# A change to a kernel

A Trainium2 kernel in Tile. Each change is traced through the code before it is run; then its result is given, and at the end why.

## The inputs

From the reference program:

~~~python
kernel_name = 'mk_flamingo_gated_d4_seqx_r8_4bab1d'
~~~

The reference program's inputs, by name, type and shape:

~~~text
x: float32 [16, 128, 128]
ctx_1024: float32 [16, 128, 128]
itok_SxS2_0_2016: int32 [128, 128]
g_xattn: float32 [4]
g_ffn: float32 [4]
L0_xattn_Wg: float32 [128, 8]
L0_xattn_bg: float32 [8]
L0_xattn_W1: float32 [8, 128, 512]
L0_xattn_b1: float32 [8, 512]
L0_xattn_W2: float32 [8, 512, 128]
L0_xattn_b2: float32 [8, 128]
L0_ffn_w1: float32 [512, 128]
L0_ffn_b1: float32 [512]
L0_ffn_w2: float32 [128, 512]
L0_ffn_b2: float32 [128]
L1_xattn_Wq: float32 [128, 128]
L1_xattn_Wk: float32 [128, 128]
L1_xattn_Wv: float32 [128, 128]
L1_xattn_Wo: float32 [128, 128]
L1_ffn_sel_w: float32 [1024, 128]
L1_ffn_sel_b: float32 [1024]
L1_ffn_comp_w: float32 [8, 128, 128]
L1_ffn_comp_b: float32 [8, 128]
L2_xattn_igate_w: float32 [8, 384]
L2_xattn_igate_b: float32 [8]
L2_xattn_fgate_w: float32 [8, 384]
L2_xattn_fgate_b: float32 [8]
L2_xattn_rpe: float32 [2017, 128]
L2_xattn_ln_w: float32 [128]
L2_xattn_ln_b: float32 [128]
L2_ffn_router_w: float32 [8, 128]
L2_ffn_w1: float32 [8, 128, 512]
L2_ffn_b1: float32 [8, 512]
L2_ffn_w2: float32 [8, 512, 128]
L2_ffn_b2: float32 [8, 128]
L3_xattn_Wq: float32 [128, 128]
L3_xattn_Wk: float32 [128, 128]
L3_xattn_Wv: float32 [128, 128]
L3_xattn_gru_wi: float32 [384, 128]
L3_xattn_gru_wh: float32 [384, 128]
L3_xattn_gru_bi: float32 [384]
L3_xattn_gru_bh: float32 [384]
L3_xattn_slot_norm_w: float32 [128]
L3_xattn_input_norm_w: float32 [128]
L3_ffn_W1: float32 [512, 128]
L3_ffn_b1: float32 [512]
L3_ffn_W2: float32 [128, 512]
L3_ffn_b2: float32 [128]
~~~

## The kernel

This version passes the check below. Parts that the changes do not touch are left out, as marked.

~~~python
from contextlib import ExitStack
import concourse.bass as bass
import concourse.tile as tile
from concourse import mybir
from concourse.masks import make_identity
from concourse._compat import with_exitstack
F32 = mybir.dt.float32
BF16 = mybir.dt.bfloat16
F16 = mybir.dt.float16
FP8 = mybir.dt.float8e4
I32 = mybir.dt.int32
U32 = mybir.dt.uint32
AF = mybir.ActivationFunctionType
ALU = mybir.AluOpType
AX = mybir.AxisListType
P = 128
NB = 16
NJ = 4
BJ = NB // NJ
N = BJ * P
NE = 8
NF = 4
class Kernel:
    def __init__(self, ctx, tc, a):
        self.tc, self.nc, self.a = tc, tc.nc, a
        pool = lambda name, bufs, **kw: ctx.enter_context(tc.tile_pool(name=name, bufs=bufs, **kw))
        self.const = pool("const", 1)
        self.wts = pool("weights", 1)
        self.work = pool("work", 2)
        self.small = pool("small", 3)
        self.psum_stack = ctx.enter_context(ExitStack())
        self.banks(mm=4, tr=2, acc=2)
        self.dram = pool("dram", 1, space=bass.MemoryType.DRAM)
        self.turn = 0
        self.positions_stack = ctx.enter_context(ExitStack())
        self.positions = self.positions_stack.enter_context(tc.tile_pool(name="positions", bufs=1, side="right"))
    def banks(self, **bufs):
        self.bufs = bufs
        self.psum_stack.close()
        self.psum = self.psum_stack.enter_context(self.tc.tile_pool(name="psum", bufs=1, space=bass.MemoryType.PSUM))
    def ps(self, tag):
        tag = tag if tag in self.bufs else "bank"
        return self.psum.tile([P, 512], F32, tag=tag, name=f"ps_{tag}", bufs=self.bufs[tag])
    def w2k(self, name):
        return self.work.tile([P, 512], F32, tag="w2k", name=name, bufs=13)
    def sq(self, name, dtype=F32):
        return self.small.tile([P, P], dtype, tag="sq", name=name, bufs=14)
    def sm(self, shape, name, dtype=F32, bufs=None):
        return self.small.tile(list(shape), dtype, tag=name, name=name, bufs=bufs)
    def copy(self, out, in_):
        self.turn ^= 1
        if self.turn:
            self.nc.scalar.copy(out, in_)
        else:
            self.nc.vector.tensor_copy(out, in_)
    def mm(self, out, lhsT, rhs, start=True, stop=True):
        self.nc.tensor.matmul(out, lhsT, rhs, start=start, stop=stop)
    def transpose(self, out, in_):
        n = in_.shape[0]
        self.nc.tensor.transpose(out, in_, self.ident[:n, :n])
    def load(self, name, shape, pattern=None, tag=None, **kw):
        t = self.wts.tile(list(shape), F32, tag=tag or name, name=f"sb_{name}")
        src = self.a[name]
        if pattern:
            src = src.rearrange(pattern, **kw)
        self.nc.sync.dma_start(out=t, in_=src)
        return t
    def load_rows(self, name, n, tag=None):
        t = self.wts.tile([P, n], F32, tag=tag or name, name=f"sb_{name}")
        self.nc.sync.dma_start(out=t, in_=self.a[name].partition_broadcast(P))
        return t
    def constants(self):
        nc, const = self.nc, self.const
        self.ident = const.tile([P, P], F32, name="ident")
        make_identity(nc, self.ident)
        self.ones = const.tile([P, P], F32, name="ones")
        nc.vector.memset(self.ones, 1.0)
        self.tri = const.tile([P, P], F32, name="tri")
        nc.gpsimd.affine_select(
            out=self.tri, in_=self.ones, pattern=[[1, P]], compare_op=ALU.is_ge, fill=0.0, base=0,
            channel_multiplier=-1,
        )
        self.hm8x4 = self.head_mask(8, 4)
        self.hm16x8 = self.head_mask(16, 8)
        self.half = const.tile([P, 2], F32, name="half")
        nc.gpsimd.affine_select(
            out=self.half[:, 0:1], in_=self.ones[:, 0:1], pattern=[[0, 1]], compare_op=ALU.is_ge, fill=0.0,
            base=63, channel_multiplier=-1,
        )
        nc.gpsimd.affine_select(
            out=self.half[:, 1:2], in_=self.ones[:, 0:1], pattern=[[0, 1]], compare_op=ALU.is_ge, fill=0.0,
            base=-64, channel_multiplier=1,
        )
        self.iota = const.tile([P, P], F32, name="iota")
        nc.gpsimd.iota(self.iota, pattern=[[1, P]], base=0, channel_multiplier=0, allow_small_or_imprecise_dtypes=True)
        self.desc8 = const.tile([P, 8], F32, name="desc8")
# ... lines 97 to 99 left out
    def head_mask(self, width, n):
        nc = self.nc
        every = self.const.tile([P, P // width], F32, name=f"every{width}x{n}")
# ... lines 103 to 110 left out
        mask = self.const.tile([P, n], F32, name=f"mask{width}x{n}")
        nc.vector.tensor_reduce(mask, every.rearrange("p (g h) -> p h g", h=n), AX.X, ALU.add)
        return mask
    def neg_half(self, pool, n):
        t = pool.tile([P, n], F32, name="neg_half")
        self.nc.gpsimd.memset(t, -0.5)
        return t
    def layernorm(self, j, keep=None, twice=False, pow=None):
        nc = self.nc
        st = self.sm([P, BJ, 6], "ln_st")
        mv = self.sm([P, BJ, 2], "ln_mv")
        for i in range(BJ):
            nc.vector.bn_stats(st[:, i, :], self.x[:, BJ * j + i, :])
            nc.vector.bn_aggr(mv[:, i, :], st[:, i, :])
        rs = self.sm([P, BJ], "ln_rs")
        if pow is None:
            self.rsqrt(rs, mv[:, :, 1], 1e-5)
        else:
            nc.vector.tensor_scalar(rs, mv[:, :, 1], 1e-5, None, ALU.add)
            nc.gpsimd.tensor_tensor(rs, rs, pow, ALU.pow)
        xn = keep if keep is not None else self.w2k("xn").rearrange("p (b d) -> p b d", b=BJ)
        for i in range(BJ):
            nc.vector.tensor_scalar(
                xn[:, i, :], self.x[:, BJ * j + i, :], mv[:, i, 0:1], rs[:, i : i + 1], ALU.subtract, ALU.mult
            )
        pt = self.ps("tr")
        for i in range(BJ):
            self.transpose(pt[:, i * P : (i + 1) * P], xn[:, i, :])
        if twice:
            nc.scalar.activation(self.chunk(self.xnT, j), pt, AF.Copy, scale=2.0)
        else:
            self.copy(self.chunk(self.xnT, j), pt)
        return xn
    def normed_rows(self, j, half):
# ... lines 145 to 153 left out
        xn = self.w2k("xn").rearrange("p (b d) -> p b d", b=BJ)
        done = [
            nc.vector.tensor_scalar(
                xn[:, i, :], self.x[:, BJ * j + i, :], mv[:, i, 0:1], rs[:, i : i + 1], ALU.subtract, ALU.mult
            )
            for i in range(BJ)
        ]
        return xn, done[1::2]
    def behind(self, dma, after):
        self.tc.add_manual_dep(
            dma.ins, after.ins.name,
            mybir.DependencyInfo(mybir.DependencyClass.Sync, mybir.DependencyReason.SCHED_ONLY),
            reason="gathers are spread",
        )
    def rsqrt(self, out, in_, eps):
        nc = self.nc
        nc.vector.tensor_scalar(out, in_, eps, None, ALU.add)
        nc.scalar.activation(out, out, AF.Sqrt)
        nc.vector.reciprocal(out, out)
    def chunk(self, t, j):
        return t[:, BJ * j : BJ * (j + 1), :].rearrange("p b t -> p (b t)")
    def add(self, b, out, gate):
        self.nc.vector.scalar_tensor_tensor(
            self.x[:, b, :], out, self.gate[:, gate : gate + 1], self.x[:, b, :], ALU.mult, ALU.add
        )
    def add_chunk(self, j, out, gate):
        x = self.chunk(self.x, j)
        self.nc.vector.scalar_tensor_tensor(x, out, self.gate[:, gate : gate + 1], x, ALU.mult, ALU.add)
def bc(ap, shape):
    return ap.to_broadcast(list(shape))
def pipeline(n, *stages):
    kept = {}
    for t in range(n + max(lag for _, lag in stages)):
        for s, (fn, lag) in enumerate(stages):
            u = t - lag
            if 0 <= u < n:
                kept[u, s] = fn(u, kept.pop((u, s - 1))) if s else fn(u)
def l0_xattn(k):
    nc = k.nc
    NBLK = 2 * NB + NE - 1
    M = 1.5 * 2.0**23
    wg = k.load("L0_xattn_Wg", [P, NE])
    bg = k.load_rows("L0_xattn_bg", NE)
    b2 = k.wts.tile([P, NE, P], F32, name="l0_b2")
# ... lines 198 to 200 left out
    along = k.const.tile([P, P], BF16, name="l0_along")
    nc.vector.tensor_copy(along, k.iota)
    down = k.const.tile([P, 1], F32, name="l0_down")
    nc.gpsimd.iota(down, pattern=[[0, 1]], base=0, channel_multiplier=1, allow_small_or_imprecise_dtypes=True)
    on = k.const.tile([P, NE, NB], F32, name="l0_on")
    nc.vector.memset(on, 1.0)
    nc.vector.memset(on[:, :, 0:1], 0.0)
    rows_d = k.dram.tile([NB * P, P], F32, name="l0_rows_d")
    for j in range(NJ):
        xn, done = k.normed_rows(j, half)
        for d in done:
            k.gather(d)
        nc.sync.dma_start(out=rows_d[N * j : N * (j + 1)].rearrange("(b t) d -> t b d", b=BJ), in_=xn)
    lg = k.ps("mm")[:, : NB * NE].rearrange("p (b e) -> p b e", b=NB)
# ... lines 215 to 219 left out
    at = k.sq("l0_at", U32).rearrange("p (b e) -> p b e", b=NB)
    for b in range(NB):
        nc.vector.max(best[:, b, :], sc[:, b, :])
        nc.vector.max_index(at[:, b, :], best[:, b, :], sc[:, b, :])
    atf = k.sm([P, NB, 2], "l0_atf", bufs=1)
    nc.vector.tensor_copy(atf, at[:, :, 0:2])
    hot = k.w2k("l0_hot")[:, : 2 * P].rearrange("p (b i e) -> p b i e", b=NB, i=2)
    nc.vector.tensor_tensor(
        hot, bc(k.iota[:, 0:NE].unsqueeze(1).unsqueeze(1), [P, NB, 2, NE]), bc(atf.unsqueeze(3), [P, NB, 2, NE]),
        ALU.is_equal,
    )
    both = k.sq("l0_both")
    nc.vector.tensor_add(both.rearrange("p (b e) -> p b e", b=NB), hot[:, :, 0, :], hot[:, :, 1, :])
    pc, pa = k.ps("acc")[:, :P], k.ps("acc")[:, :P]
    k.mm(pa, k.ones, both)
    k.mm(pc, k.tri, both)
    by_e = lambda t: t.rearrange("p (b e) -> p e b", b=NB)
    base = k.sm([P, NE, NB], "l0_base", bufs=1)
    nc.vector.tensor_copy(base, by_e(pa))
    upto = k.sm([P, NE, NB], "l0_upto", bufs=1)
    nc.vector.tensor_tensor_scan(
        upto.rearrange("p e b -> p (e b)"), on.rearrange("p e b -> p (e b)"), base.rearrange("p e b -> p (e b)"), 0.0,
        ALU.mult, ALU.add,
    )
    nc.vector.tensor_sub(base, upto, base)
    blocks, ends = k.sm([P, NE], "l0_blocks", bufs=1), k.sm([P, NE], "l0_ends", bufs=1)
    nc.vector.tensor_scalar(blocks, upto[:, :, NB - 1], 1.0 / P, 63.5 / P, ALU.mult, ALU.add)
    nc.vector.tensor_scalar(blocks, blocks, M, None, ALU.add)
    nc.vector.tensor_scalar(blocks, blocks, -M, None, ALU.add)
    nc.vector.tensor_tensor_scan(ends, k.ones[:, 0:NE], blocks, 0.0, ALU.mult, ALU.add)
    nc.vector.tensor_sub(blocks, ends, blocks)
    nc.vector.tensor_scalar(blocks, blocks, float(P), -1.0, ALU.mult, ALU.add)
    nc.vector.tensor_tensor(base, base, bc(blocks.unsqueeze(2), [P, NE, NB]), ALU.add)
    place = k.sq("l0_place")
    nc.vector.tensor_tensor(by_e(place), by_e(pc), base, ALU.add)
    picked = k.w2k("l0_picked")[:, : 2 * P].rearrange("p (b i e) -> p b i e", b=NB, i=2)
    nc.vector.tensor_tensor(
        picked, hot, bc(place.rearrange("p (b e) -> p b e", b=NB).unsqueeze(2), [P, NB, 2, NE]), ALU.mult
    )
    row = k.sm([P, 2 * NB], "l0_row", bufs=1)
    nc.vector.tensor_reduce(row, picked.rearrange("p b i e -> p (b i) e"), AX.X, ALU.add)
    block, off = k.sm([P, 2 * NB], "l0_block", bufs=1), k.sm([P, 2 * NB], "l0_off", bufs=1)
    nc.vector.tensor_scalar(block, row, 1.0 / P, -63.5 / P, ALU.mult, ALU.add)
    nc.vector.tensor_scalar(block, block, M, None, ALU.add)
    nc.vector.tensor_scalar(block, block, -M, None, ALU.add)
    nc.vector.scalar_tensor_tensor(off, block, -float(P), row, ALU.mult, ALU.add)
    blockb = k.sm([P, 2 * NB], "l0_blockb", BF16, bufs=1)
    nc.vector.tensor_copy(blockb, block)
    of = k.work.tile([P, 2 * NB, 2, NBLK], BF16, tag="l0_of", name="l0_of", bufs=1)
    nc.vector.tensor_tensor(
        of[:, :, 1], bc(along[:, 0:NBLK].unsqueeze(1), [P, 2 * NB, NBLK]), bc(blockb.unsqueeze(2), [P, 2 * NB, NBLK]),
        ALU.is_equal,
    )
    for i in range(2):
        nc.vector.tensor_tensor(
            of[:, i::2, 0], of[:, i::2, 1], bc(along[:, 0:NB].unsqueeze(2), [P, NB, NBLK]), ALU.mult
        )
    nc.vector.tensor_scalar(of[:, :, 1], of[:, :, 1], down, None, ALU.mult)
    pn = k.ps("mm")[: 2 * NBLK, :P]
    for n in range(2 * NB):
        if n % NB == 0:
            os = k.work.tile([P, NB, P], BF16, tag="w4k", name="l0_o", bufs=3)
        done = nc.vector.tensor_scalar(os[:, n % NB, :], along, off[:, n : n + 1], None, ALU.is_equal)
        k.mm(pn, of[:, n].rearrange("p c n -> p (c n)"), os[:, n % NB, :], start=n == 0, stop=n == 2 * NB - 1)
        if n % 4 == 3:
            k.gather(done)
    tokT = k.sq("l0_tokT")[: 2 * NBLK, :]
    nc.vector.tensor_copy(tokT, pn)
    pt = k.ps("tr")[:, : 2 * NBLK]
    k.transpose(pt, tokT)
    tok2 = k.sm([P, NBLK], "l0_tok2", bufs=1)
    nc.vector.tensor_scalar(tok2, pt[:, 0:NBLK], float(P), None, ALU.mult)
    tok = k.sm([P, NBLK], "l0_tok", I32, bufs=1)
    nc.vector.tensor_tensor(tok, tok2, pt[:, NBLK:], ALU.add)
    ended = k.w2k("l0_ended")[:, : NBLK * NE].rearrange("p (n e) -> p n e", e=NE)
    nc.vector.tensor_tensor(
        ended, bc(k.iota[:, 0:NBLK].unsqueeze(2), [P, NBLK, NE]), bc(ends.unsqueeze(1), [P, NBLK, NE]), ALU.is_ge
    )
    whose = k.sm([P, NBLK], "l0_whose", bufs=1)
    nc.vector.tensor_reduce(whose, ended, AX.X, ALU.add)
    expert = k.sm([P, NBLK], "l0_expert", I32, bufs=1)
    nc.vector.tensor_scalar(expert, whose, float(NE - 1), None, ALU.min)
    k.l0_rows = rows = k.sm([P, 2 * NB], "l0_rows", I32, bufs=1)
    nc.vector.tensor_copy(rows, row)
    w = k.sm([P, NB, 2], "l0_w", bufs=1)
    k.l0_w = w
    nc.vector.tensor_tensor(w, best[:, :, 0:2], bc(best[:, :, 0:1], [P, NB, 2]), ALU.subtract)
    nc.scalar.activation(w, w, AF.Exp)
    den = k.sm([P, NB], "l0_den", bufs=1)
    nc.vector.tensor_reduce(den, w, AX.X, ALU.add)
    nc.vector.reciprocal(den, den)
    nc.vector.tensor_scalar(den, den, k.gate[:, 0:1], None, ALU.mult)
    nc.vector.tensor_tensor(w, w, bc(den.unsqueeze(2), [P, NB, 2]), ALU.mult)
    DEPTH = 7
    w1 = k.wts.tile([P, DEPTH, 512 + NF], F32, tag="w16a", name="l0_w1")
    known = "clamped to the number of experts on the chip"
    numbers = []
    STEP = 13
    for n in range(0, NBLK, STEP):
        _, v = nc.values_load_multi_w_load_instructions(
            expert[0:1, n : n + STEP], [mybir.EngineType.SP, mybir.EngineType.Activation, mybir.EngineType.DVE],
# ... lines 321 to 324 left out
    out_d = k.dram.tile([NBLK * P, P], F32, name="l0_out_d")
    k.l0_out_d = out_d
    def fetched(n):
        xs = k.small.tile([P, P], F32, tag="l0_xs", name="l0_xs", bufs=4)
        nc.gpsimd.indirect_dma_start(
            out=xs, out_offset=None, in_=rows_d,
            in_offset=bass.IndirectOffsetOnAxis(ap=tok[:, n : n + 1].bitcast(U32), axis=0),
        )
        first = w1[:, n % DEPTH, :]
        nc.sync.dma_start(
            out=first, in_=k.a["L0_xattn_w1b"][bass.ds(numbers[n], 1)].rearrange("e p f -> (e p) f")
        )
        return xs, first
    def turned(n, args):
        xs, first = args
        pt = k.ps("tr")[:, :P]
        k.transpose(pt, xs)
        xT = k.sq("l0_xT")
        nc.scalar.copy(xT, pt)
        second = k.w2k("l0_w2")
        nc.scalar.copy(second, w2[:, bass.ds(numbers[n], 1), :].rearrange("p e f -> p (e f)"))
        return xT, first, second
    def hidden(n, args):
        xT, first, second = args
        ph, h = k.ps("mm"), k.w2k("l0_h")
        for f in range(NF):
            cols = slice(f * P, (f + 1) * P)
            k.mm(ph[:, cols], first[:, cols], xT)
        for f in range(NF):
            cols = slice(f * P, (f + 1) * P)
            bias = first[:, 512 + f : 513 + f]
            if f:
                nc.vector.tensor_scalar(h[:, cols], ph[:, cols], bias, 0.0, ALU.add, ALU.max)
            else:
                nc.scalar.activation(h[:, cols], ph[:, cols], AF.Relu, bias=bias)
        return h, second
    def output(n, args):
        h, second = args
        py = k.ps("acc")[:, :P]
        for f in range(NF):
            cols = slice(f * P, (f + 1) * P)
            k.mm(py, h[:, cols], second[:, cols], start=f == 0, stop=f == NF - 1)
        y = k.sq("l0_y")
        done = nc.vector.tensor_tensor(
            y, py, b2[:, bass.ds(numbers[n], 1), :].rearrange("p e d -> p (e d)"), ALU.add
        )
        nc.sync.dma_start(out=out_d[n * P : (n + 1) * P], in_=y)
        if n % 3 == 2:
            k.gather(done)
    pipeline(NBLK, (fetched, 0), (turned, 4), (hidden, 5), (output, 6))
def l0_returned(k, b):
    nc = k.nc
    for i in range(2):
        y = k.small.tile([P, P], F32, tag="l0_xs", name="l0_back", bufs=4)
        dma = nc.gpsimd.indirect_dma_start(
            out=y, out_offset=None, in_=k.l0_out_d,
            in_offset=bass.IndirectOffsetOnAxis(ap=k.l0_rows[:, 2 * b + i : 2 * b + i + 1].bitcast(U32), axis=0),
        )
        if len(k.l0_added) > 1:
            k.behind(dma, k.l0_added[-2])
        k.l0_added.append(
            nc.vector.scalar_tensor_tensor(
                k.x[:, b, :], y, k.l0_w[:, b, i : i + 1], k.x[:, b, :], ALU.mult, ALU.add
            )
        )
def l0_ffn(k):
    nc = k.nc
    w1 = k.load("L0_ffn_w1T", [P, 512], tag="ffn_w1")
    b1 = k.load("L0_ffn_b1T", [P, NF])
    w2 = k.load("L0_ffn_w2T", [P, NF, P], "(c p) d -> p c d", tag="ffn_w2", p=P)
    b2 = k.load_rows("L0_ffn_b2", P, tag="ffn_b2")
    wq, bq = k.wts.tile([P, NF, P], FP8, name="l0_wq"), k.wts.tile([P, P], F16, name="l0_bq")
    nc.vector.tensor_copy(wq, w2, saturate=False)
    nc.vector.tensor_copy(bq, b2)
    k.l0_added = []
    for b in range(BJ):
        l0_returned(k, b)
    def hidden(j):
        k.layernorm(j)
        hq = k.work.tile([P, NF, N], FP8, tag="w4k", name="l0f_q", bufs=3)
        for f in range(NF):
            ph = k.ps("mm")
            k.mm(ph, w1[:, f * P : (f + 1) * P], k.chunk(k.xnT, j))
            nc.scalar.activation(hq[:, f, :], ph, AF.Relu, bias=b1[:, f : f + 1], saturate=False)
            if j + 1 < NJ:
                l0_returned(k, BJ * (j + 1) + f)
            if j and f % 2:
                turn_positions(k, 2 * (j - 1) + f // 2)
        return hq
    def output(j, hq):
        py = k.ps("acc")
        for i in range(BJ):
            for f in range(NF):
                k.mm(
                    py[:, i * P : (i + 1) * P], hq[:, f, i * P : (i + 1) * P], wq[:, f, :],
                    start=f == 0, stop=f == NF - 1,
                )
        y = k.work.tile([P, N], F16, tag="w2k", name="l0f_y", bufs=13)
        nc.vector.tensor_tensor(
            y.rearrange("p (b d) -> p b d", b=BJ), py.rearrange("p (b d) -> p b d", b=BJ),
            bc(bq.unsqueeze(1), [P, BJ, P]), ALU.add,
        )
        k.add_chunk(j, y, 4)
    pipeline(NJ, (hidden, 0), (output, 1))
def l1_xattn(k):
    nc = k.nc
    k.banks(bank=8)
    H, DH, G = 16, 8, 4
    scale = DH**-0.5
    wq, wk, wv, wo = (k.load(f"L1_xattn_W{n}T", [P, P], tag=f"W{n}") for n in "qkvo")
    by_h = lambda t: t.rearrange("p (h s) -> p h s", h=4)
    neg = k.const.tile([P, 4], F32, name="l1_neg")
    nc.gpsimd.memset(neg, -1.0)
    for g in range(G):
        rows = neg[32 * g : 32 * g + 32, :]
        nc.gpsimd.affine_select(
            out=rows, in_=rows, pattern=[[-2, 4]], compare_op=ALU.is_ge, fill=0.0, base=0, channel_multiplier=1
        )
        nc.gpsimd.affine_select(
            out=rows, in_=rows, pattern=[[2, 4]], compare_op=ALU.is_ge, fill=0.0, base=1, channel_multiplier=-1
        )
    odd = k.const.tile([P, P], F32, name="l1_odd")
    nc.vector.tensor_reduce(
        odd[:, 0:1], k.ident.rearrange("p (n c) -> p c n", c=2)[:, 0:1, :], AX.X, ALU.add
    )
    sel = k.const.tile([P, P], F32, name="l1_sel")
    nc.vector.tensor_copy(sel[:, 0:64], bc(odd[:, 0:1], [P, 64]))
    nc.vector.tensor_scalar(sel[:, 64:P], sel[:, 0:64], -1.0, 1.0, ALU.mult, ALU.add)
    tops = [k.const.tile([P, P], F32, name=f"l1_top{n}") for n in range(3)]
    for t in tops:
        nc.vector.memset(t, 0.0)
    two = k.wts.tile([P, 2, BJ, H, 32], F32, tag="w16b", name="l1_v")
    vs = [two[:, n] for n in range(2)]
    for v in vs:
        nc.gpsimd.memset(v, 0.0)
        nc.gpsimd.memset(v[0:64, :, :, DH : DH + 1], 1.0)
        nc.gpsimd.memset(v[64:P, :, :, 2 * DH + 1 : 2 * DH + 2], 1.0)
    qkT = {}
    def project(j):
        k.layernorm(j)
        qkT[j] = (k.w2k("l1_qT"), k.w2k("l1_kT"))
        for out, w, src in zip(qkT[j], (wq, wk), (k.xnT, k.ctxT)):
            pq = k.ps("mm")
            k.mm(pq, w, k.chunk(src, j))
            nc.scalar.copy(out, pq)
    def project_values(j):
        pv = k.ps("mm")
        for i in range(BJ):
            k.mm(pv[:, i * P : (i + 1) * P], k.ctxT[:, BJ * j + i, :], wv)
        pv4 = pv.rearrange("p (b h d) -> p b h d", b=BJ, h=H)
        nc.scalar.copy(vs[j % 2][0:64, :, :, 0:DH], pv4[0:64])
        nc.scalar.activation(vs[j % 2][64:P, :, :, DH + 1 : 2 * DH + 1], pv4[64:P], AF.Copy, scale=2.0)
    def masked(b):
        j, i = divmod(b, BJ)
        out = []
        for name, src in zip(("l1_qz", "l1_kz"), qkT[j]):
            z = k.w2k(name)
            nc.gpsimd.tensor_tensor(
                by_h(z), bc(src[:, i * P : (i + 1) * P].unsqueeze(1), [P, 4, P]), bc(k.hm8x4.unsqueeze(2), [P, 4, P]),
                ALU.mult,
            )
            out.append(z)
        return out
    def queries(b):
        if b == 0:
            project(0)
            project_values(0)
        if b % BJ == 2 and b // BJ + 1 < NJ:
            project(b // BJ + 1)
        if b % BJ == 3 and b // BJ + 1 < NJ:
            project_values(b // BJ + 1)
        return masked(b)
    def maxima(b, qk):
        qz, kz = qk
        j, i = divmod(b, BJ)
        top = tops[b % 3]
        ss = [k.ps("mm") for _ in range(G)]
        for g in range(G):
            rows = slice(32 * g, 32 * g + 32)
            k.mm(ss[g], qkT[j][0][rows, i * P : (i + 1) * P], kz[rows, :])
        for g in range(G):
            done = nc.vector.tensor_reduce(
                top[:, 32 * g : 32 * g + 8], ss[g].rearrange("p (n s) -> p n s", n=8), AX.X, ALU.max
            )
        k.gather(done)
        return qz, top
    def turned(b, qt):
        qz, top = qt
        pt = k.ps("tr")[:, :P]
        k.transpose(pt, top)
        t = k.sq("l1_topT")
        nc.scalar.copy(t, pt)
        mz = k.w2k("l1_mz")
        nc.gpsimd.tensor_tensor(
            by_h(mz), bc(t.unsqueeze(1), [P, 4, P]), bc(neg.unsqueeze(2), [P, 4, P]), ALU.mult
        )
        return qz, mz
    def weights(b, qm):
        qz, mz = qm
        j, i = divmod(b, BJ)
        ss = [k.ps("mm") for _ in range(G)]
        for n in range(2):
            for g in range(G):
                rows = slice(32 * g, 32 * g + 32)
                if n == 0:
                    k.mm(ss[g], qkT[j][1][rows, i * P : (i + 1) * P], qz[rows, :], stop=False)
                else:
                    k.mm(ss[g], sel[rows, :], mz[rows, :], start=False)
        out = []
        for g in range(G):
            a = k.w2k("l1_a")
            nc.scalar.activation(a, ss[g], AF.Exp, scale=scale)
            out.append(a)
        return out
    def values(b, ws):
        j, i = divmod(b, BJ)
        po = k.ps("acc")
        for g in range(G):
            for h in range(4):
                k.mm(
                    po[32 * h : 32 * h + 32, g * P : (g + 1) * P], vs[j % 2][:, i, 4 * g + h, :],
                    ws[g][:, h * P : (h + 1) * P],
                )
        oT = k.w2k("l1_oT")
        nc.scalar.copy(oT, po)
        return oT
    def normed(b, oT):
        pt = k.ps("tr")
        for g in range(G):
            k.transpose(pt[:, g * P : (g + 1) * P], oT[:, g * P : (g + 1) * P])
        o = pt.rearrange("p (h w) -> p h w", w=32)[:, :, 0 : 2 * (DH + 1)].rearrange("p h (c d) -> p c h d", c=2)
# ... lines 556 to 558 left out
        for c in range(2):
            done = nc.vector.tensor_tensor(
                y[:, c * P : (c + 1) * P].rearrange("p (h d) -> p h d", h=H), o[:, c, :, 0:DH],
                bc(r[:, c].unsqueeze(2), [P, H, DH]), ALU.mult,
            )
        k.gather(done)
        return y
    def output(b, y):
        pt = k.ps("tr")[:, :P]
        for c in range(2):
            k.mm(pt, y[:, c * P : (c + 1) * P], k.ident, start=c == 0, stop=c == 1)
        yT = k.sq("l1_yT")
        nc.scalar.copy(yT, pt)
        return yT
    def projected(b, yT):
        pz = k.ps("acc")[:, :P]
        k.mm(pz, yT, wo)
        k.add(b, pz, 1)
    state = {}
    stages = [
        (queries, 0), (maxima, 1), (weights, 2), (values, 3), (normed, 4), (projected, 6), (output, 5), (turned, 1)
    ]
    after = {
        maxima: queries, turned: maxima, weights: turned, values: weights, normed: values, output: normed,
        projected: output,
    }
    for t in range(NB + 6):
        for fn, lag in stages:
            b = t - lag
            if 0 <= b < NB:
                args = (state.pop((after[fn], b)),) if fn in after else ()
                state[fn, b] = fn(b, *args)
def l1_ffn(k):
    nc = k.nc
    C = 8
    w = k.wts.tile([P, 2, C, P], F32, tag="w16a", name="l1f_w")
# ... lines 595 to 598 left out
    places = [
        k.wts.tile([P, C, N], F32, tag="w16b", name="l1f_odd"),
# ... lines 601 to 603 left out
    def logits(j, c):
        if c == 0:
            tops[j] = k.w2k("l1f_top")
        l, top = places[j % 2][:, c, :], tops[j]
        pl = k.ps("mm")
        k.mm(pl, sw[:, c, :], k.chunk(k.xnT, j))
        nc.scalar.activation(l, pl, AF.Identity, bias=sb[:, c : c + 1])
        if c == 0:
            done = nc.vector.tensor_scalar(top, pl, sb[:, c : c + 1], None, ALU.add)
        else:
            done = nc.vector.scalar_tensor_tensor(top, pl, sb[:, c : c + 1], top, ALU.add, ALU.max)
        k.gather(done)
    def chosen(j, c):
        d = places[j % 2][:, c, :]
        nc.gpsimd.tensor_tensor(d, d, tops[j], ALU.subtract)
        es[c] = e = k.w2k("l1f_e")
        nc.scalar.activation(e, d, AF.Exp)
        pc = k.ps("mm")
        k.mm(pc, cw[:, c, :], k.chunk(k.xnT, j))
        nc.scalar.activation(pc, pc, AF.Identity, bias=cb[:, c : c + 1])
        if c < C - 1:
            nc.vector.copy_predicated(pc, d.bitcast(U32), bests[j])
        bests[j] = pc
        if c % 2 == 0:
            nc.gpsimd.tensor_tensor(e, e, es[c + 1], ALU.add)
            if c == C - 2:
                tots[j] = k.ps("acc")
            k.mm(tots[j], k.ident, e, start=c == C - 2, stop=c == 0)
    def finished(j):
        r, f = k.w2k("l1f_r"), k.w2k("l1f_f")
        nc.vector.reciprocal(r, tots[j])
        nc.vector.tensor_scalar(f, r, -1.0, 1.0, ALU.mult, ALU.add)
        nc.gpsimd.tensor_tensor(f, f, r, ALU.add)
        y = k.w2k("l1f_y")
        nc.vector.tensor_tensor(y, bests[j], f, ALU.mult)
        return y
    def output(j, y):
        pt = k.ps("tr")
        for i in range(BJ):
            k.transpose(pt[:, i * P : (i + 1) * P], y[:, i * P : (i + 1) * P])
        k.add_chunk(j, pt, 5)
    k.layernorm(0)
    ys = {}
    for j in range(NJ + 1):
        for c in range(C):
            if j < NJ:
                logits(j, c)
            if j:
                chosen(j - 1, C - 1 - c)
            n, now = divmod(C * j + c - 3, 3)
            if 0 <= n <= P // 8 - 6 and not now:
                turn_positions(k, n + 6)
            if c == 3 and j + 1 < NJ:
                k.layernorm(j + 1)
            if c == 3 and j > 1:
                output(j - 2, ys.pop(j - 2))
        if j:
            ys[j - 1] = finished(j - 1)
    output(NJ - 1, ys.pop(NJ - 1))
    k.banks(mm=4, tr=2, acc=2)
def gather_positions(k):
    nc = k.nc
    G = P // 2 + 1
    at = k.const.tile([P, G], I32, name="itokT")
    nc.gpsimd.dma_start(out=at, in_=k.a["itokT"])
    k.pe = k.positions.tile([P, P, P], F32, name="pe")
    k.gathers = list(range(G))
    def gather(after):
        if k.gathers:
            g = k.gathers.pop(0)
            dma = nc.gpsimd.indirect_dma_start(
                out=k.pe[:, g if g < G - 1 else P - 1, :], out_offset=None, in_=k.a["L2_xattn_rpe"],
                in_offset=bass.IndirectOffsetOnAxis(ap=at[:, g : g + 1].bitcast(U32), axis=0),
            )
            k.behind(dma, after)
    k.gather = gather
def turn_positions(k, n):
    at = k.pe[:, 4 * n : 4 * n + 4, :] if n < P // 8 else k.pe[:, P - 1 : P, :]
    pt = k.ps("tr")
    width = at.shape[1] * P
    for i in range(at.shape[1]):
        k.transpose(pt[:, i * P : (i + 1) * P], at[:, i, :])
    k.nc.scalar.activation(at.rearrange("p v d -> p (v d)"), pt[:, :width], AF.Copy, scale=4.0)
def l2_xattn(k):
    nc = k.nc
    H, DH, G = 8, 16, 4
    gw = k.wts.tile([P, 3, 2 * H], F32, tag="l2_gw", name="l2_gw")
    gb = k.wts.tile([P, 2 * H], F32, tag="l2_gb", name="l2_gb")
    for n, gate in enumerate(("igate", "fgate")):
        cols = slice(n * H, n * H + H)
        nc.sync.dma_start(out=gw[:, :, cols], in_=k.a[f"L2_xattn_{gate}_wT"].rearrange("(c p) h -> p c h", p=P))
        nc.sync.dma_start(out=gb[:, cols], in_=k.a[f"L2_xattn_{gate}_b"].partition_broadcast(P))
    lnw = k.load_rows("L2_xattn_ln_w", P)
    lnb = k.load_rows("L2_xattn_ln_b", P)
    nc.gpsimd.tensor_scalar(lnw, lnw, 1.0, k.gate[:, 2:3], ALU.add, ALU.mult)
    nc.gpsimd.tensor_scalar(lnb, lnb, k.gate[:, 2:3], None, ALU.mult)
    half = k.neg_half(k.positions, 2 * H)
    own = k.positions.tile([P, 2], F32, name="l2_own")
# ... lines 702 to 707 left out
    nc.vector.tensor_add(centre, centre, k.ident)
    for j in range(NJ):
        k.layernorm(j, pow=half[:, :BJ])
    vx = k.wts.tile([P, NB, H, 32], F32, tag="w16b", name="l2_vx")
    nc.gpsimd.memset(vx[:, :, :, DH:], 0.0)
    nc.gpsimd.memset(vx[:, :, :, DH : DH + 1], 1.0)
    def centred(j):
        pv = k.ps("acc")
        for i in range(BJ):
            k.mm(pv[:, i * P : (i + 1) * P], k.ctxT[:, BJ * j + i, :], centre)
        nc.scalar.copy(
            vx[:, BJ * j : BJ * (j + 1), :, 0:DH].rearrange("p b h d -> p (b h) d"),
            pv.rearrange("p (n d) -> p n d", d=DH),
        )
    sq = k.sq
    g, low = sq("l2_g"), sq("l2_low")
    gm_d = k.dram.tile([P, P], F32, name="l2_gm_d")
# ... lines 725 to 769 left out
    quarter = k.positions.tile([P, H], F32, name="l2_quarter")
    nc.vector.tensor_scalar(quarter, k.hm16x8, 0.25, None, ALU.mult)
    def queries(n):
        q = k.work.tile([P, 2, 4, H, NB], F32, tag="w4k", name="l2_qz", bufs=3)
        for c, v in enumerate((4 * n, 123 - 4 * n)):
            (nc.gpsimd if c else nc.vector).tensor_tensor(
                q[:, c], bc(by_v[:, v : v + 4, :].unsqueeze(2), [P, 4, H, NB]),
                bc(quarter.unsqueeze(1).unsqueeze(3), [P, 4, H, NB]), ALU.mult,
            )
        return q
    def hops(n, q):
        out = []
        for c, v in enumerate((4 * n, 123 - 4 * n)):
            ph = k.ps("mm")
            for i in range(4):
                at = (v + i) * P if c == 0 else (126 - v - i) * P + 127 - v - i
                k.mm(ph[:, i * P : (i + 1) * P], flat[:, at : at + P], q[:, c, i].rearrange("p h b -> p (h b)"))
            out.append((v, ph))
        for v, ph in out:
            nc.scalar.copy(k.pe[:, v : v + 4, :].rearrange("p v q -> p (v q)"), ph)
    def last():
        q = k.sq("l2_q127")
        nc.vector.tensor_tensor(
            q.rearrange("p (h b) -> p h b", h=H), bc(by_v[:, P - 1, :].unsqueeze(1), [P, H, NB]),
            bc(quarter.unsqueeze(2), [P, H, NB]), ALU.mult,
        )
        ph = k.ps("acc")[:, :P]
        k.mm(ph, k.pe[:, P - 1, :], q)
        k.copy(k.pe[:, P - 1, :], ph)
    def biased(j):
        x = k.x[:, BJ * j : BJ * (j + 1), :]
        nc.gpsimd.tensor_tensor(x, x, bc(lnb.unsqueeze(1), [P, BJ, P]), ALU.add)
    chain = gates()
    ready = {0: queries(0), 1: queries(1)}
    for n in range(P // 8):
        if n + 2 < P // 8:
            ready[n + 2] = queries(n + 2)
        hops(n, ready.pop(n))
        next(chain, None)
        if n % 4 == 1:
# ... lines 810 to 836 left out
    def scores(u, cms):
        q = k.positions.tile([P, 2, 2, P], F32, tag="l2_q2", name="l2_q2", bufs=2)
# ... lines 839 to 857 left out
    def values(u, cs):
# ... lines 859 to 865 left out
        oT = k.positions.tile([P, 512], F32, tag="l2_oT", name="l2_oT", bufs=1)
# ... lines 867 to 871 left out
    def normed(u, pt):
# ... lines 873 to 877 left out
        t = k.positions.tile([P, n, DH], F32, tag="l2_t", name="l2_t", bufs=2)
# ... lines 879 to 888 left out
    def added(u, args):
        t, y, ss, over_d = args
        nc.vector.tensor_tensor(t, y, over_d(ss), ALU.mult)
        tb = t.rearrange("p (b h) d -> p b (h d)", b=2)
        x = k.x[:, 2 * u : 2 * u + 2, :]
        nc.vector.tensor_tensor(tb, tb, bc(lnw.unsqueeze(1), [P, 2, P]), ALU.mult)
        nc.vector.tensor_tensor(x, x, tb, ALU.add)
    pipeline(NB // 2, (decays, 0), (scores, 1), (values, 2), (normed, 2), (added, 3))
    k.positions_stack.close()
def l2_ffn(k):
    nc = k.nc
    CAP = max(1, int(P * 2.0 / NE) + 1)
    W = NE * CAP
    HB = NB // 2
    NK, WK = 3, W // 3
    k.l3_stack = ExitStack()
    k.l3_pool = k.l3_stack.enter_context(k.tc.tile_pool(name="l3_in", bufs=1, side="right"))
    stack = ExitStack()
    big = stack.enter_context(k.tc.tile_pool(name="l2f", bufs=1, side="right"))
    w1 = k.load("L2_ffn_w1", [P, NE, 512], "e d f -> d e f", tag="w16b")
    w2 = k.load("L2_ffn_w2", [P, NE * NF, P], "e (c p) d -> p (e c) d", tag="w16a", p=P)
    rw = k.load("L2_ffn_router_wT", [P, NE])
    b1 = k.load("L2_ffn_b1T", [P, NE * NF])
    b2 = k.load("L2_ffn_b2T", [P, NE])
    xn = big.tile([P, NB, P], F32, name="l2f_xn")
    for j in range(NJ):
        k.layernorm(j, keep=xn[:, BJ * j : BJ * (j + 1), :])
    ps = k.ps("mm")[:, :P]
# ... lines 917 to 940 left out
    at = k.sm([P, 8], "l2f_at", U32, bufs=1)
# ... lines 942 to 951 left out
    slot = sq("l2f_slot")
# ... lines 953 to 956 left out
    slots = bc(k.iota[:, 1 : CAP + 1].unsqueeze(1), [P, NE, CAP])
    of_b = lambda t, b: bc(t[:, b * NE : (b + 1) * NE].unsqueeze(2), [P, NE, CAP])
    def one_hot(b):
        o = k.w2k("l2f_o")[:, :W]
        nc.vector.tensor_tensor(o.rearrange("p (e c) -> p e c", e=NE), of_b(slot, b), slots, ALU.is_equal)
        return o
    tok = big.tile([P, NE, NB, CAP], F32, name="l2f_tok")
    def gather(b, o):
        pg = k.ps("mm")[:, :W]
        k.mm(pg, xn[:, b, :], o)
        k.copy(tok[:, :, b, :], pg.rearrange("p (e c) -> p e c", e=NE))
    pipeline(NB, (one_hot, 0), (gather, 1))
    y = big.tile([P, NB, NE, CAP], F32, name="l2f_y")
    n = HB * CAP
    def hidden(u):
        e, half = divmod(u, 2)
        src = tok[:, e, HB * half : HB * (half + 1), :].rearrange("p b c -> p (b c)")
        hs = []
        for f in range(NF):
            ph, h = k.ps("mm")[:, :n], k.w2k("l2f_h")[:, :n]
            k.mm(ph, w1[:, e, f * P : (f + 1) * P], src)
            nc.scalar.activation(h, ph, AF.Gelu, bias=b1[:, e * NF + f : e * NF + f + 1])
            hs.append(h)
        return hs
    def output(u, hs):
        e, half = divmod(u, 2)
        py = k.ps("acc")[:, :n]
        for f in range(NF):
            k.mm(py, w2[:, e * NF + f, :], hs[f], start=f == 0, stop=f == NF - 1)
        nc.vector.tensor_scalar(
            y[:, HB * half : HB * (half + 1), e, :], py.rearrange("p (b c) -> p b c", b=HB), b2[:, e : e + 1],
            None, ALU.add,
        )
    pipeline(2 * NE, (hidden, 0), (output, 1))
    def gated(b):
        o = one_hot(b)
        o3 = o.rearrange("p (e c) -> p e c", e=NE)
        nc.gpsimd.tensor_tensor(o3, o3, of_b(scf, b), ALU.mult)
        return o
    def turned(b, o):
        out = []
        for src in (o, y[:, b].rearrange("p e c -> p (e c)")):
            pt = k.ps("tr")
            for n in range(NK):
                k.transpose(pt[:WK, n * P : (n + 1) * P], src[:, n * WK : (n + 1) * WK])
            t = k.w2k("l2f_t")
            k.copy(t[:WK, : NK * P], pt[:WK, : NK * P])
            out.append(t)
        return out
    def scatter(b, ts):
        po = k.ps("acc")[:, :P]
        for n in range(NK):
            cols = slice(n * P, (n + 1) * P)
            k.mm(po, ts[0][:WK, cols], ts[1][:WK, cols], start=n == 0, stop=n == NK - 1)
        k.add(b, po, 6)
    pipeline(NB, (gated, 0), (turned, 1), (scatter, 2))
    stack.close()
def l3_inputs(k):
# ... lines 1015 to 1025 left out
    k.l3_rs = rs = pool.tile([P, NB], F32, name="l3_rs")
    k.l3_k = pool.tile([P, NJ, N], F32, name="l3_k")
    k.l3_v = pool.tile([P, NB, P + 1], F32, name="l3_v")
    ss = k.sm([P, NB], "l3_ss", bufs=1)
    for j in range(NJ):
        c = k.w2k("l3_ctx").rearrange("p (b d) -> p b d", b=BJ)
        nc.sync.dma_start(out=c, in_=k.a["ctx"][BJ * j : BJ * (j + 1)].rearrange("b t d -> t b d"))
# ... lines 1033 to 1045 left out
def l3_xattn(k):
    nc = k.nc
    k.banks(tr=2, s=1, u=1, r=1, z=1, n=1, i=1)
    stack = ExitStack()
    pool = stack.enter_context(k.tc.tile_pool(name="l3", bufs=2, side="right"))
    once = stack.enter_context(k.tc.tile_pool(name="l3_once", bufs=1, side="right"))
    w2k = lambda name: pool.tile([P, N], F32, tag=name, name=name)
# ... lines 1053 to 1055 left out
    bg = once.tile([P, 3], F32, name="l3_bg")
# ... lines 1057 to 1062 left out
    gate = once.tile([P, 1], F32, name="l3_gate")
# ... lines 1064 to 1066 left out
    cols = lambda i: slice(i * P, (i + 1) * P)
    state = lambda u: k.chunk(k.xnT, u % NJ)
    def turn(out, src):
        for i in range(BJ):
            k.transpose(out[:, cols(i)], src[:, cols(i)])
    def scaled(src, eps):
        ss, rs = k.sm([P, BJ], "l3_ss4"), k.sm([P, BJ], "l3_rs4")
        for i in range(BJ):
            nc.scalar.activation(k.sq("l3_junk"), src[:, cols(i)], AF.Square, accum_out=ss[:, i : i + 1])
        nc.gpsimd.tensor_scalar(ss, ss, 1.0 / P, eps, ALU.mult, ALU.add)
        nc.gpsimd.tensor_tensor(rs, ss, half, ALU.pow)
        sn = w2k("l3_sn")
        nc.vector.tensor_tensor(by_b(sn), by_b(src), over(rs), ALU.mult)
        return sn
    def first(j):
        xn = k.layernorm(j, twice=True, pow=half).rearrange("p b d -> p (b d)")
        return scaled(xn, 1e-6)
    def normed(u):
        pt = k.ps("tr")
        turn(pt, state(u))
        return scaled(pt, 4e-6)
    def turned(sn):
        pt, snT = k.ps("tr"), w2k("l3_snT")
        turn(pt, sn)
        nc.vector.tensor_copy(snT, pt)
        return snT
    def attend(u, snT):
        j = u % NJ
        s = k.ps("s")
        for i in range(BJ):
# ... lines 1097 to 1109 left out
        v = pool.tile([P, BJ, P + 1], F32, tag="l3_vs", name="l3_vs")
# ... lines 1111 to 1114 left out
    def updates(u, sev):
# ... lines 1116 to 1129 left out
        return up
    def hidden(u):
        pg = [k.ps(n) for n in "rzn"]
        for n, p in enumerate(pg):
            k.mm(p, wh[:, cols(n)], state(u), stop=n == 2)
        nc.scalar.activation(pg[2], pg[2], AF.Identity, bias=bg[:, 2:3])
        return pg
    def turned_up(up):
        pt, upT = k.ps("tr"), w2k("l3_upT")
        turn(pt, up)
        nc.scalar.copy(upT, pt)
        return upT
# ... lines 1142 to 1156 left out
    def next_state(u, znk):
        z, n, keep = znk
        nc.vector.scalar_tensor_tensor(n, z, 1.0, n, ALU.add, ALU.mult)
        nc.vector.scalar_tensor_tensor(state(u), keep, -0.5, n, ALU.mult, ALU.add)
    def last(j):
        pt = k.ps("tr")
        turn(pt, state(j))
        x = k.chunk(k.x, j)
        nc.vector.scalar_tensor_tensor(x, pt, gate, x, ALU.mult, ALU.add)
    U = 3 * NJ
    sn, at, ups, hid = {}, {}, {}, {}
    for t in range(-1, U + 3):
        a, b, c, d = t + 1, t - 1, t - 2, t - 3
        late = None
        if 0 <= d < U:
            late = gates(d, ups.pop(d), hid.pop(d))
        if 0 <= b < U:
            snT = turned(sn.pop(b))
        if 0 <= c < U:
            up = updates(c, at.pop(c))
        if late:
            next_state(d, late)
        if 0 <= c < U:
            hid[c] = hidden(c)
        if 0 <= b < U:
            at[b] = attend(b, snT)
        if 0 <= c < U:
            ups[c] = turned_up(up)
        if a < NJ:
            sn[a] = first(a)
        elif a < U:
            sn[a] = normed(a)
        elif a - U < NJ:
            last(a - U)
    stack.close()
    k.l3_stack.close()
    k.banks(mm=4, tr=2, acc=2)
def l3_ffn(k):
    nc = k.nc
    b1 = k.load("L3_ffn_b1T", [P, NF])
    b2 = k.load_rows("L3_ffn_b2", P, tag="ffn_b2")
    def ternary(w):
        tot = k.sm([P, 1], "l3f_tot")
        nc.vector.tensor_reduce(tot, w, AX.X, ALU.add, apply_absolute_value=True)
        pm = k.ps("mm")[:, 0:1]
        k.mm(pm, k.ones, tot)
        nc.vector.tensor_scalar(tot, pm, 1.0 / (P * 512), 1e-8, ALU.mult, ALU.max)
        nc.vector.reciprocal(tot, tot)
        t = k.w2k("l3f_t")
        nc.vector.tensor_scalar(t, w, tot, -1.0, ALU.mult, ALU.max)
        nc.vector.tensor_scalar(t, t, 1.0, 1.5 * 2.0**23, ALU.min, ALU.add)
        nc.vector.scalar_tensor_tensor(t, t, -1.5 * 2.0**23, w, ALU.add, ALU.subtract)
        nc.vector.tensor_add(w, w, t)
    w1 = k.load("L3_ffn_W1T", [P, 512], tag="ffn_w1")
    w2 = k.load("L3_ffn_W2T", [P, NF, P], "(c p) d -> p c d", tag="ffn_w2", p=P)
    ternary(w1)
    ternary(w2.rearrange("p c d -> p (c d)"))
    def hidden(j):
        k.layernorm(j)
        hs = []
        for f in range(NF):
            ph, h = k.ps("mm"), k.w2k("l3f_h")
            k.mm(ph, w1[:, f * P : (f + 1) * P], k.chunk(k.xnT, j))
            nc.scalar.activation(h, ph, AF.Gelu, bias=b1[:, f : f + 1])
            hs.append(h)
        return hs
    def output(j, hs):
        py = k.ps("acc")
        for i in range(BJ):
            for f in range(NF):
                k.mm(
                    py[:, i * P : (i + 1) * P], hs[f][:, i * P : (i + 1) * P], w2[:, f, :],
                    start=f == 0, stop=f == NF - 1,
                )
        y = k.w2k("l3f_y")
        nc.vector.tensor_tensor(
            y.rearrange("p (b d) -> p b d", b=BJ), py.rearrange("p (b d) -> p b d", b=BJ),
            bc(b2.unsqueeze(1), [P, BJ, P]), ALU.add,
        )
        k.add_chunk(j, y, 7)
    pipeline(NJ, (hidden, 0), (output, 1))
LAYERS = [l0_xattn, l0_ffn, l1_xattn, l1_ffn, l2_xattn, l2_ffn, l3_xattn, l3_ffn]
@with_exitstack
def kernel_body(ctx: ExitStack, tc: tile.TileContext, a: dict, out: bass.AP):
    nc = tc.nc
    k = Kernel(ctx, tc, a)
    k.constants()
    k.x = k.const.tile([P, NB, P], F32, name="x")
    k.xnT = k.const.tile([P, NB, P], F32, name="xnT")
    k.ctxT = k.const.tile([P, NB, P], F32, name="ctxT")
    nc.sync.dma_start(out=k.ctxT, in_=a["ctxT"])
    for j in range(NJ):
        nc.scalar.dma_start(
            out=k.x[:, BJ * j : BJ * (j + 1), :], in_=a["x"][BJ * j : BJ * (j + 1)].rearrange("b t d -> t b d")
        )
    k.gate = k.const.tile([P, 8], F32, name="gate")
    nc.sync.dma_start(out=k.gate[:, 0:4], in_=a["g_xattn"].partition_broadcast(P))
    nc.sync.dma_start(out=k.gate[:, 4:8], in_=a["g_ffn"].partition_broadcast(P))
    nc.scalar.activation(k.gate, k.gate, AF.Tanh)
    gather_positions(k)
    for layer in LAYERS:
        layer(k)
    for j in range(NJ):
        nc.sync.dma_start(
            out=out[BJ * j : BJ * (j + 1)].rearrange("b t d -> t b d"), in_=k.x[:, BJ * j : BJ * (j + 1), :]
        )
def laid_out(inputs):
    import numpy as np
    a = {n: np.asarray(v) for n, v in inputs.items()}
    cols = lambda v: v.reshape(-1, P).T
    ctx = a.pop("ctx_1024")
    a["ctx"] = ctx
    a["ctxT"] = ctx.transpose(2, 0, 1)
    w1, b1 = a.pop("L0_xattn_W1"), a.pop("L0_xattn_b1")
    a["L0_xattn_w1b"] = np.concatenate([w1, b1.reshape(NE, NF, P).transpose(0, 2, 1)], axis=2)
    a["L0_xattn_W2"] = a["L0_xattn_W2"].reshape(NE, NF, P, P).transpose(0, 2, 1, 3).reshape(NE, P, NF * P)
    for n in ("L0_ffn_w1", "L0_ffn_w2"):
        a[n + "T"] = a.pop(n).T
    a["L0_ffn_b1T"] = cols(a.pop("L0_ffn_b1"))
    for n in "qkvo":
        a[f"L1_xattn_W{n}T"] = a.pop(f"L1_xattn_W{n}").T
    a["L1_ffn_sel_wT"] = a.pop("L1_ffn_sel_w").reshape(P, -1, P).transpose(2, 1, 0)
    a["L1_ffn_comp_wT"] = a.pop("L1_ffn_comp_w").transpose(2, 0, 1)
    a["L1_ffn_sel_bT"] = a.pop("L1_ffn_sel_b").reshape(P, -1)
    a["L1_ffn_comp_bT"] = a.pop("L1_ffn_comp_b").T
    itok = a.pop("itok_SxS2_0_2016")
    rows = [np.concatenate([itok[g, : g + 1], itok[P - 2 - g, : P - 1 - g]]) for g in range(P // 2)]
    a["itokT"] = np.stack(rows + [itok[P - 1]], axis=1)
    for n in "if":
        a[f"L2_xattn_{n}gate_wT"] = a.pop(f"L2_xattn_{n}gate_w").T
    a["L2_ffn_router_wT"] = a.pop("L2_ffn_router_w").T
    for n in (
        "L2_ffn_b1", "L3_xattn_gru_bi", "L3_xattn_gru_bh", "L3_xattn_slot_norm_w", "L3_xattn_input_norm_w",
        "L3_ffn_b1",
    ):
        a[n + "T"] = cols(a.pop(n))
    for n in (
        "L2_ffn_b2", "L3_xattn_Wv", "L3_xattn_gru_wi", "L3_xattn_gru_wh", "L3_ffn_W1",
        "L3_ffn_W2",
    ):
        a[n + "T"] = a.pop(n).T
    return {n: np.ascontiguousarray(v) for n, v in a.items()}
def kernel(**inputs):
# ... lines 1300 to 1304 left out
    for name, v in laid_out(inputs).items():
        arrays[f"in_{name}"] = v
        aps[name] = nc.dram_tensor(f"in_{name}", v.shape, mybir.dt.from_np(v.dtype), kind="ExternalInput").ap()
    out = nc.dram_tensor("out_0", (NB, P, P), F32, kind="ExternalOutput").ap()
# ... lines 1309 to 1313 left out
~~~

## The check

Each version is built for the chip and then run in the instruction-level simulator with its race detector on. The run must end, and the outputs must be finite and agree with the reference within bounds. A version can fail by a data race, a semaphore race, a deadlock, NaN or inf, wrong values, a read of memory that it has not written, or a refusal by the build. The simulator fills memory that was never written with NaN and refuses most reads of bytes that still belong to an earlier tile. Tile gives a tile its slot at its first write; tiles of one tag take their slots in the order in which the code first writes them, while other ready work may be reordered; a deadlock over slots is found when the kernel is built.

## Change 1, to the kernel above

~~~diff
--- before.py
+++ after.py
@@ -397,8 +397,11 @@
     nc.vector.tensor_copy(wq, w2, saturate=False)
     nc.vector.tensor_copy(bq, b2)
     k.l0_added = []
-    for b in range(BJ):
+    k.banks(bank=8)
+    for b in range(2 * BJ):
         l0_returned(k, b)
+    for n in range(7):
+        turn_positions(k, n)
     def hidden(j):
         k.layernorm(j)
         hq = k.work.tile([P, NF, N], FP8, tag="w4k", name="l0f_q", bufs=3)
@@ -406,10 +409,6 @@
             ph = k.ps("mm")
             k.mm(ph, w1[:, f * P : (f + 1) * P], k.chunk(k.xnT, j))
             nc.scalar.activation(hq[:, f, :], ph, AF.Relu, bias=b1[:, f : f + 1], saturate=False)
-            if j + 1 < NJ:
-                l0_returned(k, BJ * (j + 1) + f)
-            if j and f % 2:
-                turn_positions(k, 2 * (j - 1) + f // 2)
         return hq
     def output(j, hq):
         py = k.ps("acc")
@@ -425,10 +424,9 @@
             bc(bq.unsqueeze(1), [P, BJ, P]), ALU.add,
         )
         k.add_chunk(j, y, 4)
-    pipeline(NJ, (hidden, 0), (output, 1))
-def l1_xattn(k):
+    return hidden, output
+def l1_xattn(k, ffn):
     nc = k.nc
-    k.banks(bank=8)
     H, DH, G = 16, 8, 4
     scale = DH**-0.5
     wq, wk, wv, wo = (k.load(f"L1_xattn_W{n}T", [P, P], tag=f"W{n}") for n in "qkvo")
@@ -459,7 +457,7 @@
         nc.gpsimd.memset(v, 0.0)
         nc.gpsimd.memset(v[0:64, :, :, DH : DH + 1], 1.0)
         nc.gpsimd.memset(v[64:P, :, :, 2 * DH + 1 : 2 * DH + 2], 1.0)
-    qkT = {}
+    qkT, hq = {}, {}
     def project(j):
         k.layernorm(j)
         qkT[j] = (k.w2k("l1_qT"), k.w2k("l1_kT"))
@@ -486,13 +484,22 @@
             out.append(z)
         return out
     def queries(b):
+        j, i = divmod(b, BJ)
         if b == 0:
+            ffn[1](0, ffn[0](0))
             project(0)
             project_values(0)
-        if b % BJ == 2 and b // BJ + 1 < NJ:
-            project(b // BJ + 1)
-        if b % BJ == 3 and b // BJ + 1 < NJ:
-            project_values(b // BJ + 1)
+        if b < NB - 2 * BJ:
+            l0_returned(k, 2 * BJ + b)
+        if j + 1 < NJ:
+            if i == 0:
+                hq[0] = ffn[0](j + 1)
+            if i == 1:
+                ffn[1](j + 1, hq.pop(0))
+            if i == 2:
+                project(j + 1)
+            if i == 3:
+                project_values(j + 1)
         return masked(b)
     def maxima(b, qk):
         qz, kz = qk
@@ -506,7 +513,8 @@
             done = nc.vector.tensor_reduce(
                 top[:, 32 * g : 32 * g + 8], ss[g].rearrange("p (n s) -> p n s", n=8), AX.X, ALU.max
             )
-        k.gather(done)
+        if b >= NB // 2:
+            k.gather(done)
         return qz, top
     def turned(b, qt):
         qz, top = qt
@@ -650,9 +658,9 @@
                 logits(j, c)
             if j:
                 chosen(j - 1, C - 1 - c)
-            n, now = divmod(C * j + c - 3, 3)
-            if 0 <= n <= P // 8 - 6 and not now:
-                turn_positions(k, n + 6)
+            n, now = divmod(C * j + c - 5, 3)
+            if 0 <= n <= P // 8 - 7 and not now:
+                turn_positions(k, n + 7)
             if c == 3 and j + 1 < NJ:
                 k.layernorm(j + 1)
             if c == 3 and j > 1:
@@ -1235,7 +1243,9 @@
         )
         k.add_chunk(j, y, 7)
     pipeline(NJ, (hidden, 0), (output, 1))
-LAYERS = [l0_xattn, l0_ffn, l1_xattn, l1_ffn, l2_xattn, l2_ffn, l3_xattn, l3_ffn]
+def l0_ffn_l1_xattn(k):
+    l1_xattn(k, l0_ffn(k))
+LAYERS = [l0_xattn, l0_ffn_l1_xattn, l1_ffn, l2_xattn, l2_ffn, l3_xattn, l3_ffn]
 @with_exitstack
 def kernel_body(ctx: ExitStack, tc: tile.TileContext, a: dict, out: bass.AP):
     nc = tc.nc
~~~

### Trace

1. The hunks in order.
 - `l0_ffn` head: `k.banks(bank=8)` moves here. Eight `l0_returned` calls replace four, and `turn_positions` 0..6 run up front.
 - `hidden(j)` loses its inner `l0_returned` and `turn_positions` calls.
 - `l0_ffn` returns `hidden, output`; `l1_xattn(k, ffn)` drops its own `banks` call.
 - `qkT, hq = {}, {}`.
 - `queries`: feed-forward 0 runs at b=0, `l0_returned(k, 8 + b)` for b<8, `ffn[0](j+1)` at i=0 and `ffn[1](j+1)` at i=1. `project` stays at i=2 and `project_values` at i=3.
 - `maxima`: gathers only for b>=8.
 - `l1_ffn`: turns start at 7, at trips 5+3n.
 - `LAYERS`: a wrapper joins the two layers.

2. Are the position rows gathered before they are turned? `l0_xattn` issues 2 per chunk over 4 chunks (8), then 8 in the n<32 loop, then 13 for NBLK=39. That makes 29, so rows 0..28 have been fetched. Turns 0..6 read rows 0..27. `turn_positions` comes after those gathers in the code, so the read is a tracked dependence.

3. Do the later counts hold? `maxima` gives 8 and `normed` 16, so 53 before `l1_ffn`. At trip t=5+3n the total is min(65, 59+3n). Turn n+7 needs rows up to 4n+31, that is 4n+32 gathers: n=0 needs 32 of 59, n=5 needs 52 of 65, n=8 needs 64 of 65. Turn 16 (n=9, trip 32 of 40) reads `pe[:, P - 1]`, which is gather 64 and was issued by trip 11. Turns 0..6 and 7..16 cover each group once.

4. Are the x blocks complete before each feed-forward? Chunks 0 and 1 (blocks 0..7) return in `l0_ffn`. Blocks 8..11 return at b=0..3, ahead of `ffn[0](2)` at b=4. Blocks 12..15 return at b=4..7, ahead of `ffn[0](3)` at b=8. `l0_xs` has 4 slots and each tile is consumed by the add that follows it. `hq.pop(0)` at i=1 finds the value stored at i=0. Names and data order hold.

5. `xnT` chunk j+1 is written by the feed-forward's layernorm, read by its matmuls, then rewritten by `project(j+1)`. These are tracked accesses in code order. `hq` uses `w4k` with 3 slots and at most one is live. `banks(bank=8)` closes the old PSUM pool, and no tile from it is used afterwards.

6. Now the slots of `w2k` (13) and of `bank` (8). All of `mm`, `tr` and `acc` become `bank`, so first writes of every PSUM tile here follow a single code order. Can a `w2k` allocation wait on work whose PSUM tile comes behind it in that order? The new early layernorm is the place to test: it writes `xn` from `w2k`, and then its `pt = k.ps("tr")` is first written by transposes of `xn`.

7. The code's own stage order at trip t is queries(t), maxima(t-1), weights(t-2), values(t-3), normed(t-4), projected(t-6), output(t-5), turned(t-1). Take the unchanged call first, `project(2)` at t=6. The `w2k` tiles still owed a reader at its start are:
 - qz and kz of 5;
 - qz and mz of 4;
 - four `l1_a` of 3;
 - `oT` of 2;
 - `y` of 1, if it is `w2k` (its line is left out);
 - `l1_qT` and `l1_kT` of chunk 1.
 That is at most 12. Chunk 0's pair ended with weights(3) at t=5. `xn` takes the 13th slot, its transposes free it, and the order moves on. After that, `l1_kT` may wait for a slot while `pq` holds one bank, and seven banks remain for the stages that free slots.

8. First new call, t=0: `ffn[0](0)`, `ffn[1](0)`, `project(0)`, then `ffn[0](1)`. Only chunk 0's pair is live, so there is ample room. At t=1, `ffn[1](1)` needs one `y`, also with room.

9. Next new call, t=4, where j=1 and i=0: `hq[0] = ffn[0](j + 1)` calls `k.layernorm(2)` before `masked(4)` and before maxima(3). `w2k` tiles with a reader still to come:
 - qz(3) and kz(3), written at t=3; kz is read by maxima(3), qz by weights(3): 2.
 - qz(2) and mz(2), both read by weights(2) at t=4: 2.
 - four `l1_a` of block 1, written by weights(1) at t=3 and read by values(1) at t=4: 4.
 - `oT` of 0, written by values(0) at t=3 and read by normed(0) at t=4: 1.
 - chunk 0's pair: `qkT[j][0]` is read by maxima(3) and `qkT[j][1]` by weights(2) and weights(3): 2.
 - chunk 1's pair, projected at t=2 and read by masked(4) onwards: 2.
 The sum is 13, every slot, without relying on the unseen `y` line. `xn` of layernorm(2) is a 14th.

10. Could something release a slot first by reordering? Each reader at t=4 that would free one is a TensorE instruction, and its output is a new `bank` tile (qz(3) and chunk 0's kT wait for weights(3), at t=5):
 - kz(3) and chunk 0's qT need maxima(3)'s `ss`;
 - mz(2) and qz(2) need weights(2)'s `ss`;
 - the four `l1_a` need values(1)'s `po`;
 - `oT` needs normed(0)'s `pt`.
 All are first written in code after the layernorm's `pt`, and after the feed-forward's four `ph`. Tiles of one tag are first written in code order, so none may pass that `pt`. It needs `xn`, and `xn` needs a `w2k` slot. Chunk 1's pair also waits on `masked(4)`, whose qz and kz stand behind `xn` in `w2k` order. The eight banks do not help, since the block is in the order and not in the count.

11. Did the old code meet the same 13 at t=4? It did, but `queries(4)` ran only `masked(4)`, which takes no bank. Maxima(3) could therefore go ahead and release kz(3) and chunk 0's qT. At i=3, `project_values` takes a bank but no `w2k`. The new call is the first that chains a `w2k` allocation in front of the bank order while both chunks' pairs are live. The t=8 call has 14 owed if `y` is `w2k`, so it is no better.

12. Is t=5's `ffn[1](2)` a second case? Its `py` fills without `w2k`, so later banks could move; only the hidden half closes the cycle.

13. Weighing: the gather counts, data order and PSUM pool change hold. The slot cycle at trip 4 does not depend on timing, because both orders are fixed by the code. The forecast is that slot allocation finds no way forward while the kernel is built, which counts as a deadlock.

Verdict before the run: it deadlocks (chance of passing: 7 in 100).

### Result

The version deadlocked.

~~~text
DeadlockException: Deadlock detected!
Tile sb_L3_xattn_Wq_5790 (needed by I-5791, InstDMACopy from kernel.py::66) is waiting for a slot of tag 'Wq' of pool 'weights' (bufs=1); all of that tag's slots are held by sb_L1_xattn_WqT_1842.
Tile sb_L3_xattn_Wk_5792 (needed by I-5793, InstDMACopy from kernel.py::66) is waiting for a slot of tag 'Wk' of pool 'weights' (bufs=1); all of that tag's slots are held by sb_L1_xattn_WkT_1844.
Tile sb_L3_xattn_WvT_5794 (needed by I-5795, InstDMACopy from kernel.py::66) is waiting for a slot of tag 'Wv' of pool 'weights' (bufs=1); all of that tag's slots are held by sb_L1_xattn_WvT_1846.
Tile sb_L3_ffn_W1T_7826 (needed by I-7827, InstDMACopy from kernel.py::66) is waiting for a slot of tag 'ffn_w1' of pool 'weights' (bufs=1); all of that tag's slots are held by sb_L0_ffn_w1T_1704.
Tile sb_L2_ffn_w2_5638 (needed by I-5639, InstDMACopy from kernel.py::66) is waiting for a slot of tag 'w16a' of pool 'weights' (bufs=1); all of that tag's slots are held by l1f_w_3686.
Tile xn_2267 (needed by I-2268, InstTensorScalarPtr from kernel.py::133) is waiting for a slot of tag 'w2k' of pool 'work' (bufs=13); all of that tag's slots are held by l1_a_2210, l1_a_2212, l1_a_2214, l1_a_2216, l1_kT_1962, l1_kT_2116, l1_kz_2184, l1_mz_2241, l1_oT_2235, l1_qT_1961, l1_qT_2115, l1_qz_2123, l1_qz_2182.
If the tiles on a line above must be live at the same time, raise bufs= for their tag or give some of them another tag.
  line 1319, in kernel: with tile.TileContext(nc, schedule_with_timeline_sim=True) as tc:
~~~

## Trying a fix

Steps 9 and 10 found it: the thirteen `w2k` holders the message lists are step 9's thirteen, and `xn_2267` is layernorm(2)'s tile at t=4. The `Wq`, `Wk`, `Wv`, `ffn_w1` and `w16a` lines only follow. The repair starts `ffn[0](j + 1)` after the older pair dies.

~~~diff
--- before.py
+++ after.py
@@ -493,11 +493,9 @@
             l0_returned(k, 2 * BJ + b)
         if j + 1 < NJ:
-            if i == 0:
+            if i == 2:
                 hq[0] = ffn[0](j + 1)
-            if i == 1:
+            if i == 3:
                 ffn[1](j + 1, hq.pop(0))
-            if i == 2:
                 project(j + 1)
-            if i == 3:
                 project_values(j + 1)
         return masked(b)
~~~

At t=6 and t=7 the older pair is dead and the next is unprojected, so at most 12 `w2k` tiles are owed even if `y` is one; t=10 and t=11 match. `xn`, then `l0f_y`, then the projection's `xn` use slot 13 in turn without a later bank. `l1_kT` may wait holding one bank, as before at t=6. Masked(j+1) still follows the projection. The main risk is a hidden fault elsewhere in the merged layers. Chance of passing: 84 in 100.

The patched version passed the check.

The run confirms the build, order and values in the simulator; no chip ran it. The patch cures the fault and keeps the merged layers, but gives up the even spread: `ffn[1]` and both projections share `i == 3`. Three calls moved, `ffn[0]`, `ffn[1]` and `project`, and no run tested one of them alone. "Masked(j+1) still follows the projection" is loosely named: `masked` takes a block, and the first block of chunk j+1 is `masked(4 * (j + 1))`.

## Why change 1 failed

The deciding rule is the check's own: tiles of one tag are first written in code order, and a deadlock over slots is found at build. Before the change the feed-forward ran as a layer of its own, and within `l1_xattn` only `project` put a `w2k` tile ahead of a PSUM tile inside `queries`. It did so at `b == 0` and `b == 2`, when no older pair exists, and then at `b == 6` and `b == 10`, once the older pair's last reader, in `weights`, had been issued.

On a chip. The build stops while the instructions are being ordered, so no program exists and nothing reaches a chip.

The trace in hindsight. The forecast was right. Steps 9 and 10 decided it and hold: step 9 gives the count, and step 10 supplies the half that the message omits, the order of tag `bank`.

Recounted: 29 gathers before the turns, 53 before `l1_ffn`, 64 needed of 65 at n=8, and 12 tiles at trip 6 if `y` in `normed` is a `w2k` tile.

The 14 at trip 8 rests on that same left-out line. The failing run does not settle it, since the build stopped at trip 4. The patched version no longer makes a feed-forward call at trip 8, so its pass does not settle it either.

To carry over. When a change inserts a stage that first takes a slot from a nearly full shared tag and then a PSUM tile from a tag all stages share, count the live tiles at that call on a mid-loop trip. If every slot is held, check whether each releasing reader itself needs a tile that is ordered behind the new one.
